# A change to a kernel

A Trainium2 kernel in Tile for eight cores. Each change is traced through the code before it is run; then its result is given, and at the end why.

## The inputs

From the reference program:

~~~python
kernel_name = 'mk_prb_d1_jaxref_r4_85c1eb'
~~~

The reference program's inputs, by name, type and shape, before any split over the cores:

~~~text
L0_attn_x: bfloat16 [4, 512, 512]
L0_attn_w_in: bfloat16 [512, 2320]
L0_attn_conv_w: bfloat16 [1280, 4]
L0_attn_conv_b: bfloat16 [1280]
L0_attn_dt_bias: bfloat16 [16]
L0_attn_A_log: bfloat16 [16]
L0_attn_D: bfloat16 [16]
L0_attn_norm_w: bfloat16 [1024]
L0_attn_w_out: bfloat16 [1024, 512]
L0_ffn_W1: bfloat16 [2048, 512]
L0_ffn_W2: bfloat16 [512, 2048]
L0_ffn_W3: bfloat16 [2048, 512]
~~~

## The kernel

This version passes the check below.

~~~python
import numpy as np
import ml_dtypes
import concourse.bass as bass
from concourse import mybir
ACT = mybir.ActivationFunctionType
ALU = mybir.AluOpType
BF = mybir.dt.bfloat16
F32 = mybir.dt.float32
GROUPS = [list(range(8))]
ALL = ("core_a", "core_b", "hbm")
def input_shard_spec():
    return {
        "L0_attn_x": (("core_a", "core_b"), None, None),
        "L0_ffn_W1": (ALL, None),
        "L0_ffn_W2": (ALL, None),
        "L0_ffn_W3": (ALL, None),
    }
def _hadamard(n):
    h = np.array([[1.0]], dtype=np.float32)
    while h.shape[0] < n:
        h = np.block([[h, h], [h, -h]])
    return h.astype(np.float32)
def kernel(tc, ins, outs):
    nc = tc.nc
    pid = nc.partition_id()
    half = pid & 1
    even = pid & 6
    x_d = ins["L0_attn_x"]
    w_in = ins["L0_attn_w_in"]
    conv_w = ins["L0_attn_conv_w"]
    conv_b = ins["L0_attn_conv_b"]
    dt_bias = ins["L0_attn_dt_bias"]
    A_log = ins["L0_attn_A_log"]
    D_d = ins["L0_attn_D"]
    norm_w = ins["L0_attn_norm_w"]
    w_out = ins["L0_attn_w_out"]
    W1 = ins["L0_ffn_W1"]
    W2 = ins["L0_ffn_W2"]
    W3 = ins["L0_ffn_W3"]
    out = outs[0]
    ti = np.arange(128)
    had = _hadamard(128)
    common = np.concatenate([np.eye(128), ti[:, None] <= ti[None, :], ti[:, None] > ti[None, :], had, -had],
                            axis=1).astype(np.float32)
    tab = np.zeros((8, 128, 642), np.float32)
    tab[:, :, 0:640] = common
    tab[1::2, :, 640:] = 1.0
    tab_d = nc.inline_tensor(tab.reshape(8 * 128, 642).astype(ml_dtypes.bfloat16), "fftab")
    from contextlib import ExitStack
    st = ExitStack()
    with st:
        P1 = st.enter_context(tc.sbuf_pool(name="p1", bufs=1))
        W = st.enter_context(tc.sbuf_pool(name="wk", bufs=3))
        PM = st.enter_context(tc.psum_pool(name="pm", bufs=6))
        PT = st.enter_context(tc.psum_pool(name="pt", bufs=2))
        def sb(shape, dt, name, tag=None):
            return P1.tile(shape, dt, name=name, tag=tag or name)
        def mm_tile():
            return PM.tile([128, 512], F32, name="mm", tag="mm")
        def tr_tile():
            return PT.tile([128, 8, 128], BF, name="tr", tag="tr")
        nc.scalar.preload_act_table_set("natural_log_exp_and_others")
        ENG = mybir.EngineType
        xt = sb([128, 2, 512], BF, "xt")
        nc.sync.dma_start(out=xt[:], in_=x_d[0, bass.ds(half * 256, 256), :].rearrange("(c p) d -> p c d", p=128))
        ctab = sb([128, 642], BF, "ctab")
        nc.sync.dma_start(out=ctab[:], in_=tab_d[bass.ds(pid * 128, 128), :])
        sm = sb([10, 896], BF, "sm")
        nc.scalar.dma_start(out=sm[:, 0:512], in_=conv_w[:, :].rearrange("(b p) k -> b (p k)", p=128))
        nc.scalar.dma_start(out=sm[:, 512:640], in_=conv_b[:].rearrange("(b p) -> b p", p=128))
        xh = sb([4, 512], BF, "xh")
        nc.scalar.dma_start(out=xh[:], in_=x_d[0, bass.ds(half * 252, 4), :])
        dtb = sb([1, 16], BF, "dtb")
        nc.gpsimd.dma_start(out=dtb[:], in_=dt_bias[:].unsqueeze(0))
        alog = sb([128, 16], BF, "alog")
        nc.gpsimd.dma_start(out=alog[:], in_=A_log[:].partition_broadcast(128))
        wi = sb([128, 4, 2320], BF, "wi")
        wv = w_in[:, :].rearrange("(k p) e -> p k e", p=128)
        nc.sync.dma_start(out=wi[:, :, 2048:2320], in_=wv[:, :, 2048:2320])
        w1n = sb([128, 2, 512], BF, "w1n")
        nc.sync.dma_start(out=w1n[:], in_=W1[:, :].rearrange("(b p) d -> p b d", p=128))
        w3n = sb([128, 2, 512], BF, "w3n")
        nc.sync.dma_start(out=w3n[:], in_=W3[:, :].rearrange("(b p) d -> p b d", p=128))
        nc.sync.dma_start(out=wi[:, :, 1024:2048], in_=wv[:, :, 1024:2048])
        w2n = sb([64, 2048], BF, "w2n")
        nc.sync.dma_start(out=w2n[:], in_=W2[:, :])
        nc.sync.dma_start(out=wi[:, :, 0:1024], in_=wv[:, :, 0:1024])
        wo = sb([128, 8, 512], BF, "wo")
        nc.sync.dma_start(out=wo[:], in_=w_out[:, :].rearrange("(b p) d -> p b d", p=128))
        idb = ctab[:, 0:128]
        Tb = ctab[:, 128:256]
        Ub = ctab[:, 256:384]
        Hb = ctab[:, 384:512]
        Hn = ctab[:, 512:640]
        hf = ctab[:, 640:641]
        Ob = sb([1, 128], BF, "Ob")
        nc.gpsimd.memset(Ob[:], 1.0)
        eps = sb([128, 4], F32, "eps")
        nc.gpsimd.memset(eps[:], 1e-5)
        mv = sb([128, 3, 2], F32, "mv")
        nc.gpsimd.memset(mv[:], 1.0)
        Of = sb([128, 128], F32, "Of")
        nc.gpsimd.memset(Of[:], 1.0)
        mhalf = sb([128, 4], F32, "mhalf")
        nc.gpsimd.memset(mhalf[:], -0.5)
        nc.gpsimd.memset(sm[:, 640:896], 0.0)
        nc.gpsimd.dma_start(out=sm[0:8, 640:768], in_=norm_w[:].rearrange("(b p) -> b p", p=128))
        dsm = sb([8, 2], BF, "dsm")
        nc.gpsimd.dma_start(out=dsm[:], in_=D_d[:].rearrange("(b q) -> b q", q=2))
        TUf = sb([128, 256], F32, "TUf")
        nc.gpsimd.tensor_copy(TUf[:], ctab[:, 128:384])
        def hv(ap):
            return ap.rearrange("p (h e) -> p h e", e=64)
        st.enter_context(tc.manual_schedule(engines={ENG.PE, ENG.Activation, ENG.DVE}))
        st6 = sb([128, 3, 6], F32, "st6")
        lnv = sb([128, 3], F32, "lnv")
        rstd = sb([128, 3], F32, "rstd")
        xn = sb([128, 2, 512], BF, "xn")
        xnh = sb([4, 512], BF, "xnh")
        def rstd_of(c, n):
            nc.scalar.activation(lnv[0:n, c:c + 1], mv[0:n, c, 1:2], ACT.Ln, bias=eps[0:n, 0:1])
            nc.scalar.activation(rstd[0:n, c:c + 1], lnv[0:n, c:c + 1], ACT.Exp, scale=-0.5)
        for c in range(2):
            nc.vector.bn_stats(st6[:, c, :], xt[:, c, :])
            nc.vector.bn_aggr(mv[:, c, :], st6[:, c, :])
            rstd_of(c, 128)
        trs = tr_tile()
        tv = trs[:].rearrange("p a b -> p (a b)")
        cwv = sm[:, 0:512].rearrange("b (p k) -> b k p", k=4)
        for k in range(4):
            nc.tensor.transpose(tv[:, k * 10:(k + 1) * 10], cwv[:, k, :], idb[0:10, 0:10])
        nc.tensor.transpose(tv[:, 40:50], sm[:, 512:640], idb[0:10, 0:10])
        cwp = sb([128, 10, 4, 2], BF, "cwp")
        cbc = sb([128, 10], F32, "cbc")
        xnT = sb([128, 4, 260], BF, "xnT")
        trx = []
        for c in range(2):
            nc.vector.tensor_scalar(xn[:, c, :], xt[:, c, :], mv[:, c, 0:1], rstd[:, c:c + 1],
                                    ALU.subtract, ALU.mult)
            if c == 0:
                nc.vector.tensor_copy(cwp[:], tv[:, 0:40].rearrange("p (k b) -> p b k", k=4).unsqueeze(3)
                                      .to_broadcast([128, 10, 4, 2]))
                nc.vector.tensor_copy(cbc[:], tv[:, 40:50])
            tr = tr_tile()
            for k in range(4):
                nc.tensor.transpose(tr[:, k, :], xn[:, c, k * 128:(k + 1) * 128], idb)
            trx.append(tr)
        nc.vector.tensor_copy(xnT[:, :, 4:132], trx[0][:, 0:4, :])
        nc.scalar.copy(xnT[:, :, 132:260], trx[1][:, 0:4, :])
        nc.vector.bn_stats(st6[0:4, 2, :], xh[:])
        nc.vector.bn_aggr(mv[0:4, 2, :], st6[0:4, 2, :])
        A128 = sb([128, 16], F32, "A128")
        nc.scalar.activation(A128[:], alog[:], ACT.Exp)
        psm = mm_tile()
        for c in range(2):
            o = psm[:, c * 16:(c + 1) * 16]
            for k in range(4):
                nc.tensor.matmul(o, lhsT=xnT[:, k, 4 + c * 128:132 + c * 128], rhs=wi[:, k, 2304:2320],
                                 start=(k == 0), stop=False)
            nc.tensor.matmul(o, lhsT=Ob[0:1, :], rhs=dtb[0:1, :], start=False, stop=True)
        dtr = sb([128, 32], F32, "dtr")
        nc.vector.tensor_copy(dtr[:], psm[:, 0:32])
        dab = sb([128, 32], F32, "dab")
        nc.scalar.activation(dab[:], dtr[:], ACT.Abs)
        nc.scalar.activation(dab[:], dab[:], ACT.Exp, scale=-1.0)
        nc.scalar.activation(dab[:], dab[:], ACT.Ln, bias=1.0)
        rstd_of(2, 4)
        rh = sb([4, 1], F32, "rh")
        mine = sb([128, 3, 1024], BF, "mine")
        wa = [sb([128, 8, 1024], BF, "wa%d" % i) for i in range(3)]
        w1a, w3a, w2a = wa
        w2v = w2a[:].rearrange("p r (j d) -> p r j d", d=64)
        xp = sb([128, 10, 260], BF, "xp")
        diag = sb([128, 10, 4, 128], BF, "diag")
        def wprep(i):
            src = (w1n, w3n)[i]
            tr = tr_tile()
            for k in range(4):
                for b in range(2):
                    nc.tensor.transpose(tr[:, 2 * k + b, :], src[:, b, k * 128:(k + 1) * 128], idb)
            return tr[:].rearrange("p a b -> p (a b)")
        def proj(b):
            pm = mm_tile()
            for k in range(4):
                nc.tensor.matmul(pm[:, 0:260], lhsT=wi[:, k, 1024 + b * 128:1152 + b * 128], rhs=xnT[:, k, :],
                                 start=(k == 0), stop=(k == 3))
            nc.vector.tensor_copy(xp[:, b, :], pm[:, 0:260])
        def mkdiag(b0, n):
            m = 4 * n
            nc.vector.tensor_tensor(
                diag[:, b0:b0 + n, :, :].rearrange("p b k (e t) -> p (b k) e t", t=2),
                idb.rearrange("p (e t) -> p e t", t=2).unsqueeze(1).to_broadcast([128, m, 64, 2]),
                cwp[:, b0:b0 + n, :, :].rearrange("p b k t -> p (b k) t").unsqueeze(2).to_broadcast([128, m, 64, 2]),
                ALU.mult)
        t1 = wprep(0)
        nc.scalar.copy(mine[:, 0, :], t1)
        dt = sb([128, 2, 16], F32, "dt")
        dtf = dt[:].rearrange("p c h -> p (c h)")
        nc.vector.scalar_tensor_tensor(dtf, dtr[:], 0.0, dab[:], ALU.max, ALU.add)
        dtA = sb([128, 2, 16], F32, "dtA")
        nc.vector.scalar_tensor_tensor(dtA[:], dt[:], -1.0,
                                       A128[:].unsqueeze(1).to_broadcast([128, 2, 16]), ALU.mult, ALU.mult)
        dtAf = dtA[:].rearrange("p c h -> p (c h)")
        dtAp = sb([128, 32, 2], BF, "dtAp")
        nc.vector.tensor_copy(dtAp[:], dtAf.unsqueeze(2).to_broadcast([128, 32, 2]))
        nc.vector.tensor_tensor(rh[:], rstd[0:4, 2:3], hf[0:4, :], ALU.mult)
        nc.vector.tensor_scalar(xnh[:], xh[:], mv[0:4, 2, 0:1], rh[:], ALU.subtract, ALU.mult)
        tr = tr_tile()
        for k in range(4):
            nc.tensor.transpose(tr[:, k, 0:4], xnh[:, k * 128:(k + 1) * 128], idb[0:4, 0:4])
        nc.vector.tensor_copy(xnT[:, :, 0:4], tr[:, 0:4, 0:4])
        R = sb([128, 2, 16, 128], BF, "R")
        Lm = sb([128, 2, 16, 128], BF, "Lm")
        def mkR(c, h0, n):
            nc.vector.tensor_tensor(
                R[:, c, h0:h0 + n, :].rearrange("p h (e t) -> p h e t", t=2),
                Tb.rearrange("p (e t) -> p e t", t=2).unsqueeze(1).to_broadcast([128, n, 64, 2]),
                dtAp[:, c * 16 + h0:c * 16 + h0 + n, :].unsqueeze(2).to_broadcast([128, n, 64, 2]), ALU.mult)
        def expL(c, g):
            pm = mm_tile()
            nc.tensor.matmul(pm[:], lhsT=Ub, rhs=R[:, c, 4 * g:4 * g + 4, :].rearrange("p h l -> p (h l)"),
                             start=True, stop=True)
            nc.scalar.activation(Lm[:, c, 4 * g:4 * g + 4, :].rearrange("p h l -> p (h l)"), pm[:], ACT.Exp)
        dec = sb([128, 96], F32, "dec")
        cdec = dec[:, 32:64].rearrange("p (c h) -> p c h", c=2)
        El = dec[:, 64:96].rearrange("p (c h) -> p c h", c=2)
        mkR(0, 0, 8)
        nc.tensor.matmul(psm[:, 32:64], lhsT=TUf[:, 128:256], rhs=dtAf, start=True, stop=True)
        nc.tensor.matmul(psm[:, 64:96], lhsT=Of[:], rhs=dtAf, start=True, stop=True)
        nc.tensor.matmul(psm[:, 96:128], lhsT=TUf[:, 0:128], rhs=dtAf, start=True, stop=True)
        nc.scalar.activation(dec[:], psm[:, 32:128], ACT.Exp)
        mkR(0, 8, 8)
        proj(8)
        expL(0, 0)
        expL(0, 1)
        proj(9)
        mkR(1, 0, 8)
        expL(0, 2)
        expL(0, 3)
        mkR(1, 8, 8)
        proj(0)
        expL(1, 0)
        expL(1, 1)
        mkdiag(8, 2)
        proj(1)
        expL(1, 2)
        expL(1, 3)
        mkdiag(0, 2)
        t3 = wprep(1)
        nc.scalar.copy(mine[:, 1, :], t3)
        proj(2)
        dtp = sb([128, 32, 2], BF, "dtp")
        nc.vector.tensor_copy(dtp[:], dtf.unsqueeze(2).to_broadcast([128, 32, 2]))
        ddp = sb([128, 32, 2], BF, "ddp")
        nc.vector.tensor_tensor(ddp[:], dec[:, 0:32].unsqueeze(2).to_broadcast([128, 32, 2]),
                                dtf.unsqueeze(2).to_broadcast([128, 32, 2]), ALU.mult)
        proj(3)
        mkdiag(2, 3)
        proj(4)
        proj(5)
        mkdiag(5, 3)
        xc = sb([128, 10, 256], BF, "xc")
        def conv(b):
            pm = mm_tile()
            for k in range(4):
                nc.tensor.matmul(pm[:, 0:256], lhsT=diag[:, b, k, :], rhs=xp[:, b, 1 + k:257 + k],
                                 start=(k == 0), stop=(k == 3))
            nc.scalar.activation(xc[:, b, :], pm[:, 0:256], ACT.Silu, bias=cbc[:, b:b + 1])
        zs = sb([128, 2, 1024], BF, "zs")
        def zproj(c, j):
            pm = mm_tile()
            for k in range(4):
                nc.tensor.matmul(pm[:], lhsT=xnT[:, k, 4 + c * 128:132 + c * 128],
                                 rhs=wi[:, k, j * 512:(j + 1) * 512], start=(k == 0), stop=(k == 3))
            nc.scalar.activation(zs[:, c, j * 512:(j + 1) * 512], pm[:], ACT.Silu)
        Xt = sb([128, 2, 1024], BF, "Xt")
        Xd = sb([128, 2, 1024], BF, "Xd")
        Xdd = sb([128, 2, 1024], BF, "Xdd")
        stf = sb([128, 1024], F32, "stf")
        tmp = sb([128, 1024], F32, "tmp")
        sout = sb([128, 1024], BF, "sout")
        def xtok(j):
            tr = tr_tile()
            for c in range(2):
                for b in range(4):
                    nc.tensor.transpose(tr[:, 4 * c + b, :], xc[:, 4 * j + b, c * 128:(c + 1) * 128], idb)
            nc.scalar.copy(Xt[:, :, j * 512:(j + 1) * 512], tr[:].rearrange("p (c b) e -> p c (b e)", c=2))
        def scale_tok(dst, j, f):
            for c in range(2):
                js = slice(j * 512, (j + 1) * 512)
                nc.vector.tensor_tensor(
                    dst[:, c, js].rearrange("p (h e t) -> p h e t", h=8, t=2),
                    Xt[:, c, js].rearrange("p (h e t) -> p h e t", h=8, t=2),
                    f[:, c * 16 + 8 * j:c * 16 + 8 * j + 8, :].unsqueeze(2).to_broadcast([128, 8, 32, 2]), ALU.mult)
        def state(j):
            js = slice(j * 512, (j + 1) * 512)
            pa = mm_tile()
            nc.tensor.matmul(pa[:], lhsT=Btok[:, 0, :], rhs=Xdd[:, 0, js], start=True, stop=True)
            pb = mm_tile()
            nc.tensor.matmul(pb[:], lhsT=Btok[:, 1, :], rhs=Xdd[:, 1, js], start=True, stop=True)
            nc.scalar.copy(stf[:, js], pa[:])
            nc.vector.tensor_tensor(hv(tmp[:, js]), hv(pa[:]),
                                    cdec[:, 1, 8 * j:8 * j + 8].unsqueeze(2).to_broadcast([128, 8, 64]), ALU.mult)
            nc.vector.tensor_tensor(sout[:, js], tmp[:, js], pb[:], ALU.add)
        nc.vector.tensor_copy(sm[0:8, 768:896].rearrange("b (q e) -> b q e", q=2),
                              dsm[:].unsqueeze(2).to_broadcast([8, 2, 64]))
        tr = tr_tile()
        tv = tr[:].rearrange("p a b -> p (a b)")
        for k in range(2):
            nc.tensor.transpose(tv[:, k * 10:10 + k * 10], sm[:, 640 + k * 128:768 + k * 128], idb[0:10, 0:10])
        nwD = sb([128, 20], F32, "nwD")
        nc.vector.tensor_copy(nwD[:], tv[:, 0:20])
        dgD = sb([128, 8, 128], BF, "dgD")
        for b in range(8):
            nc.gpsimd.tensor_scalar(dgD[:, b, :], idb, nwD[:, 10 + b:11 + b], None, ALU.mult)
        for b in range(8):
            nc.gpsimd.tensor_scalar(wo[:, b, :], wo[:, b, :], nwD[:, b:b + 1], None, ALU.mult)
        rr = sb([128, 2, 512], BF, "rr")
        nc.gpsimd.tensor_tensor(rr[:], xt[:], xn[:], ALU.add)
        conv(8)
        proj(6)
        conv(9)
        proj(7)
        conv(0)
        pg = mm_tile()
        for c in range(2):
            nc.tensor.matmul(pg[:, c * 128:(c + 1) * 128], lhsT=xc[:, 8, c * 128:(c + 1) * 128],
                             rhs=xc[:, 9, c * 128:(c + 1) * 128], start=True, stop=True)
        Gm = sb([128, 2, 128], BF, "Gm")
        nc.vector.tensor_tensor(Gm[:], pg[:, 0:256].rearrange("p (c l) -> p c l", c=2),
                                Tb.unsqueeze(1).to_broadcast([128, 2, 128]), ALU.mult)
        conv(1)
        conv(2)
        conv(3)
        Btok = sb([128, 2, 128], BF, "Btok")
        tr = tr_tile()
        for c in range(2):
            nc.tensor.transpose(tr[:, c, :], xc[:, 8, c * 128:(c + 1) * 128], idb)
        nc.vector.tensor_copy(Btok[:], tr[:, 0:2, :])
        conv(4)
        xtok(0)
        conv(5)
        scale_tok(Xdd, 0, ddp)
        conv(6)
        conv(7)
        state(0)
        zproj(0, 0)
        xtok(1)
        scale_tok(Xdd, 1, ddp)
        zproj(0, 1)
        tr = tr_tile()
        trv = tr[:].rearrange("p a b -> p (a b)")
        for j in range(16):
            nc.tensor.transpose(trv[:, j * 64:(j + 1) * 64], w2n[:, j * 128:(j + 1) * 128], idb[0:64, 0:64])
        w2t = sb([128, 1024], BF, "w2t")
        nc.scalar.copy(w2t[:], trv)
        zproj(1, 0)
        state(1)
        sh = sb([128, 8, 1024], BF, "sh")
        with tc.collective(replica_groups=GROUPS, shared_outs=[sh[:]], sems=1, stream="s") as cc:
            inc = cc.remote_dma_broadcast_einops(sh[:], sout[:], remote_sem=cc.sems[0], repeat="R p f -> S p R f")
            cc.wait_inc(cc.sems[0], inc, acquire=[sh[:]])
        zproj(1, 1)
        ta = sb([128, 1024], BF, "ta")
        tb = sb([128, 1024], BF, "tb")
        for g in range(2):
            pm = mm_tile()
            nc.tensor.matmul(pm[:], lhsT=Hb, rhs=w2t[:, 0:512], start=True, stop=False)
            nc.tensor.matmul(pm[:], lhsT=(Hb, Hn)[g], rhs=w2t[:, 512:1024], start=False, stop=True)
            nc.scalar.activation(ta[:, g * 512:(g + 1) * 512], pm[:], ACT.Copy, scale=float(1.0 / np.sqrt(2048.0)))
        scale_tok(Xd, 0, dtp)
        scale_tok(Xd, 1, dtp)
        for src, dst, s in ((ta[:], tb[:], 256), (tb[:], ta[:], 128), (ta[:], mine[:, 2, :], 64)):
            n = 1024 // (2 * s)
            sv = src.rearrange("p (n t s) -> p n t s", n=n, t=2)
            dv = dst.rearrange("p (n t s) -> p n t s", n=n, t=2)
            nc.vector.tensor_tensor(dv[:, :, 0, :], sv[:, :, 0, :], sv[:, :, 1, :], ALU.add)
            nc.vector.tensor_tensor(dv[:, :, 1, :], sv[:, :, 0, :], sv[:, :, 1, :], ALU.subtract)
        with tc.collective(replica_groups=GROUPS, shared_outs=[w[:] for w in wa], sems=3, stream="w") as cc:
            incs = [cc.remote_dma_broadcast_einops(wa[i][:], mine[:, i, :], remote_sem=cc.sems[i],
                                                   repeat="R p f -> S p R f") for i in range(3)]
            for i in range(3):
                cc.wait_inc(cc.sems[i], incs[i], acquire=[wa[i][:]])
        hT = sb([128, 16, 256], BF, "hT", "R")
        def ffn_up(r):
            pg1 = mm_tile()
            pu = mm_tile()
            for pp, w in ((pg1, w1a), (pu, w3a)):
                for i in range(2):
                    for k in range(4):
                        nc.tensor.matmul(pp[:, i * 256:(i + 1) * 256],
                                         lhsT=w[:, r, k * 256 + i * 128:k * 256 + i * 128 + 128],
                                         rhs=xnT[:, k, 4:260], start=(k == 0), stop=(k == 3))
            sg = W.tile([128, 512], BF, name="sg", tag="sg")
            nc.scalar.activation(sg[:], pg1[:], ACT.Silu)
            nc.vector.tensor_tensor(hT[:, 2 * r:2 * r + 2, :].rearrange("p a b -> p (a b)"), pu[:], sg[:], ALU.mult)
        for c in range(2):
            ffn_up(c)
            nc.vector.tensor_tensor(Lm[:, c, :, :], Lm[:, c, :, :],
                                    Gm[:, c, :].unsqueeze(1).to_broadcast([128, 16, 128]), ALU.mult)
        ffn_up(2)
        S0 = sb([128, 1024], BF, "S0")
        S1 = sb([128, 1024], BF, "S1")
        nc.vector.tensor_scalar(S0[:], sh[:, bass.ds(even, 1), :].rearrange("p a f -> p (a f)"), hf[:], None, ALU.mult)
        nc.vector.tensor_tensor(hv(tmp[:]), hv(S0[:]), cdec[:, 0, :].unsqueeze(2).to_broadcast([128, 16, 64]), ALU.mult)
        nc.vector.tensor_tensor(S1[:], tmp[:], stf[:], ALU.add)
        y = sb([128, 2, 1024], BF, "y", "w2n")
        t = sb([128, 2, 1024], BF, "t", "Xt")
        ssq = sb([128, 2], F32, "ssq")
        rs2 = sb([128, 2], F32, "rs2")
        junk = sb([128, 1024], BF, "junk", "ta")
        yT = sb([128, 8, 256], BF, "yT", "Xdd")
        def yoff(c, j):
            js = slice(j * 512, (j + 1) * 512)
            pm = mm_tile()
            nc.tensor.matmul(pm[:], lhsT=xc[:, 9, c * 128:(c + 1) * 128], rhs=(S0, S1)[c][:, js],
                             start=True, stop=True)
            nc.vector.tensor_tensor(hv(t[:, c, js]), hv(pm[:]),
                                    El[:, c, 8 * j:8 * j + 8].unsqueeze(2).to_broadcast([128, 8, 64]), ALU.mult)
        def yloc(c, j):
            pm = mm_tile()
            for b in range(4):
                nc.tensor.matmul(pm[:, b * 128:(b + 1) * 128], lhsT=xc[:, 4 * j + b, c * 128:(c + 1) * 128],
                                 rhs=dgD[:, 4 * j + b, :], start=(b == 0), stop=False)
            for h in range(8):
                hh = 8 * j + h
                nc.tensor.matmul(pm[:, h * 64:(h + 1) * 64], lhsT=Lm[:, c, hh, :],
                                 rhs=Xd[:, c, hh * 64:(hh + 1) * 64], start=False, stop=False)
            return pm
        def yadd(c, j, pm):
            js = slice(j * 512, (j + 1) * 512)
            nc.tensor.matmul(pm[:], lhsT=idb, rhs=t[:, c, js], start=False, stop=True)
            nc.vector.tensor_tensor(y[:, c, js], pm[:], zs[:, c, js], ALU.mult)
        def ynorm(c):
            nc.scalar.activation(junk[:], y[:, c, :], ACT.Square, accum_out=ssq[:, c:c + 1])
            nc.vector.scalar_tensor_tensor(ssq[:, c:c + 1], ssq[:, c:c + 1], 1.0 / 1024.0, eps[:, 0:1],
                                           ALU.mult, ALU.add)
            nc.gpsimd.tensor_tensor(rs2[:, c:c + 1], ssq[:, c:c + 1], mhalf[:, 0:1], ALU.pow)
        def ytr(c):
            nc.vector.tensor_scalar(y[:, c, :], y[:, c, :], rs2[:, c:c + 1], None, ALU.mult)
            tr = tr_tile()
            for b in range(8):
                nc.tensor.transpose(tr[:, b, :], y[:, c, b * 128:(b + 1) * 128], idb)
            nc.scalar.copy(yT[:, :, c * 128:(c + 1) * 128], tr[:])
        yoff(0, 0)
        yoff(0, 1)
        ya = yloc(0, 0)
        yb = yloc(0, 1)
        ffn_up(3)
        yadd(0, 0, ya)
        yadd(0, 1, yb)
        ynorm(0)
        yoff(1, 0)
        yoff(1, 1)
        ya = yloc(1, 0)
        yb = yloc(1, 1)
        ffn_up(4)
        yadd(1, 0, ya)
        yadd(1, 1, yb)
        ynorm(1)
        ffn_up(5)
        ytr(0)
        ffn_up(6)
        ytr(1)
        ffn_up(7)
        oo = sb([128, 2, 512], BF, "oo")
        ev = sb([128, 2, 8, 512], BF, "ev", "sh")
        for c in range(2):
            cs = slice(c * 128, (c + 1) * 128)
            pm = mm_tile()
            for b in range(8):
                nc.tensor.matmul(pm[:], lhsT=yT[:, b, cs], rhs=wo[:, b, :], start=(b == 0), stop=False)
            for b in range(16):
                nc.tensor.matmul(pm[:], lhsT=hT[:, b, cs], rhs=w2v[:, :, b, :], start=False, stop=(b == 15))
            nc.vector.tensor_tensor(oo[:, c, :], pm[:], rr[:, c, :], ALU.add)
        with tc.collective(replica_groups=GROUPS, shared_outs=[ev[:]], sems=2, stream="o") as cc:
            incs = [cc.remote_dma_broadcast_einops(ev[:, c, :, :], oo[:, c, :], remote_sem=cc.sems[c],
                                                   repeat="R p f -> S p R f") for c in range(2)]
            for c in range(2):
                cc.wait_inc(cc.sems[c], incs[c], acquire=[ev[:, c, :, :]])
        ov = out[:, :, :].rearrange("b (h c p) d -> p c (b h) d", h=2, c=2, p=128)
        for c in range(2):
            nc.sync.dma_start(out=ov[:, c], in_=ev[:, c, :, :])
~~~

## The check

Each version is built for the chip and then run in the instruction-level simulator with its race detector on. The run must end, and the outputs must be finite and agree with the reference within bounds. A version can fail by a data race, a semaphore race, a deadlock, NaN or inf, wrong values, a read of memory that it has not written, or a refusal by the build. The simulator fills memory that was never written with NaN and refuses most reads of bytes that still belong to an earlier tile. Tile gives a tile its slot at its first write; tiles of one tag take their slots in the order in which the code first writes them, while other ready work may be reordered; a deadlock over slots is found when the kernel is built.

## Change 1, to the kernel above

~~~diff
--- before.py
+++ after.py
@@ -95,6 +95,8 @@
         hf = ctab[:, 640:641]
         Ob = sb([1, 128], BF, "Ob")
         nc.gpsimd.memset(Ob[:], 1.0)
+        wrm = sb([128, 128], BF, "wrm")
+        nc.gpsimd.memset(wrm[:], 0.0)
         eps = sb([128, 4], F32, "eps")
         nc.gpsimd.memset(eps[:], 1e-5)
         mv = sb([128, 3, 2], F32, "mv")
@@ -109,9 +111,15 @@
         nc.gpsimd.dma_start(out=dsm[:], in_=D_d[:].rearrange("(b q) -> b q", q=2))
         TUf = sb([128, 256], F32, "TUf")
         nc.gpsimd.tensor_copy(TUf[:], ctab[:, 128:384])
+        nc.gpsimd.tensor_copy(sm[0:8, 768:896].rearrange("b (q e) -> b q e", q=2),
+                              dsm[:].unsqueeze(2).to_broadcast([8, 2, 64]))
         def hv(ap):
             return ap.rearrange("p (h e) -> p h e", e=64)
         st.enter_context(tc.manual_schedule(engines={ENG.PE, ENG.Activation, ENG.DVE}))
+        wps = mm_tile()
+        def warm(n):
+            for _ in range(n):
+                nc.tensor.matmul(wps[:, 0:128], lhsT=wrm[:], rhs=wrm[:], start=True, stop=True)
         st6 = sb([128, 3, 6], F32, "st6")
         lnv = sb([128, 3], F32, "lnv")
         rstd = sb([128, 3], F32, "rstd")
@@ -124,6 +132,7 @@
             nc.vector.bn_stats(st6[:, c, :], xt[:, c, :])
             nc.vector.bn_aggr(mv[:, c, :], st6[:, c, :])
             rstd_of(c, 128)
+        warm(16)
         trs = tr_tile()
         tv = trs[:].rearrange("p a b -> p (a b)")
         cwv = sm[:, 0:512].rearrange("b (p k) -> b k p", k=4)
@@ -131,7 +140,8 @@
             nc.tensor.transpose(tv[:, k * 10:(k + 1) * 10], cwv[:, k, :], idb[0:10, 0:10])
         nc.tensor.transpose(tv[:, 40:50], sm[:, 512:640], idb[0:10, 0:10])
         cwp = sb([128, 10, 4, 2], BF, "cwp")
-        cbc = sb([128, 10], F32, "cbc")
+        cbc = sb([128, 50], F32, "cbc")
+        warm(10)
         xnT = sb([128, 4, 260], BF, "xnT")
         trx = []
         for c in range(2):
@@ -140,17 +150,18 @@
             if c == 0:
                 nc.vector.tensor_copy(cwp[:], tv[:, 0:40].rearrange("p (k b) -> p b k", k=4).unsqueeze(3)
                                       .to_broadcast([128, 10, 4, 2]))
-                nc.vector.tensor_copy(cbc[:], tv[:, 40:50])
+                nc.vector.tensor_copy(cbc[:], tv[:, 0:50])
             tr = tr_tile()
             for k in range(4):
                 nc.tensor.transpose(tr[:, k, :], xn[:, c, k * 128:(k + 1) * 128], idb)
             trx.append(tr)
+        A128 = sb([128, 16], F32, "A128")
+        nc.scalar.activation(A128[:], alog[:], ACT.Exp)
         nc.vector.tensor_copy(xnT[:, :, 4:132], trx[0][:, 0:4, :])
         nc.scalar.copy(xnT[:, :, 132:260], trx[1][:, 0:4, :])
         nc.vector.bn_stats(st6[0:4, 2, :], xh[:])
         nc.vector.bn_aggr(mv[0:4, 2, :], st6[0:4, 2, :])
-        A128 = sb([128, 16], F32, "A128")
-        nc.scalar.activation(A128[:], alog[:], ACT.Exp)
+        rstd_of(2, 4)
         psm = mm_tile()
         for c in range(2):
             o = psm[:, c * 16:(c + 1) * 16]
@@ -164,8 +175,9 @@
         nc.scalar.activation(dab[:], dtr[:], ACT.Abs)
         nc.scalar.activation(dab[:], dab[:], ACT.Exp, scale=-1.0)
         nc.scalar.activation(dab[:], dab[:], ACT.Ln, bias=1.0)
-        rstd_of(2, 4)
         rh = sb([4, 1], F32, "rh")
+        nc.vector.tensor_tensor(rh[:], rstd[0:4, 2:3], hf[0:4, :], ALU.mult)
+        nc.vector.tensor_scalar(xnh[:], xh[:], mv[0:4, 2, 0:1], rh[:], ALU.subtract, ALU.mult)
         mine = sb([128, 3, 1024], BF, "mine")
         wa = [sb([128, 8, 1024], BF, "wa%d" % i) for i in range(3)]
         w1a, w3a, w2a = wa
@@ -179,12 +191,12 @@
                 for b in range(2):
                     nc.tensor.transpose(tr[:, 2 * k + b, :], src[:, b, k * 128:(k + 1) * 128], idb)
             return tr[:].rearrange("p a b -> p (a b)")
-        def proj(b):
+        def proj(b, act=False):
             pm = mm_tile()
             for k in range(4):
                 nc.tensor.matmul(pm[:, 0:260], lhsT=wi[:, k, 1024 + b * 128:1152 + b * 128], rhs=xnT[:, k, :],
                                  start=(k == 0), stop=(k == 3))
-            nc.vector.tensor_copy(xp[:, b, :], pm[:, 0:260])
+            (nc.scalar.copy if act else nc.vector.tensor_copy)(xp[:, b, :], pm[:, 0:260])
         def mkdiag(b0, n):
             m = 4 * n
             nc.vector.tensor_tensor(
@@ -194,6 +206,10 @@
                 ALU.mult)
         t1 = wprep(0)
         nc.scalar.copy(mine[:, 0, :], t1)
+        tr = tr_tile()
+        for k in range(4):
+            nc.tensor.transpose(tr[:, k, 0:4], xnh[:, k * 128:(k + 1) * 128], idb[0:4, 0:4])
+        nc.vector.tensor_copy(xnT[:, :, 0:4], tr[:, 0:4, 0:4])
         dt = sb([128, 2, 16], F32, "dt")
         dtf = dt[:].rearrange("p c h -> p (c h)")
         nc.vector.scalar_tensor_tensor(dtf, dtr[:], 0.0, dab[:], ALU.max, ALU.add)
@@ -203,12 +219,6 @@
         dtAf = dtA[:].rearrange("p c h -> p (c h)")
         dtAp = sb([128, 32, 2], BF, "dtAp")
         nc.vector.tensor_copy(dtAp[:], dtAf.unsqueeze(2).to_broadcast([128, 32, 2]))
-        nc.vector.tensor_tensor(rh[:], rstd[0:4, 2:3], hf[0:4, :], ALU.mult)
-        nc.vector.tensor_scalar(xnh[:], xh[:], mv[0:4, 2, 0:1], rh[:], ALU.subtract, ALU.mult)
-        tr = tr_tile()
-        for k in range(4):
-            nc.tensor.transpose(tr[:, k, 0:4], xnh[:, k * 128:(k + 1) * 128], idb[0:4, 0:4])
-        nc.vector.tensor_copy(xnT[:, :, 0:4], tr[:, 0:4, 0:4])
         R = sb([128, 2, 16, 128], BF, "R")
         Lm = sb([128, 2, 16, 128], BF, "Lm")
         def mkR(c, h0, n):
@@ -225,47 +235,59 @@
         cdec = dec[:, 32:64].rearrange("p (c h) -> p c h", c=2)
         El = dec[:, 64:96].rearrange("p (c h) -> p c h", c=2)
         mkR(0, 0, 8)
+        proj(8)
         nc.tensor.matmul(psm[:, 32:64], lhsT=TUf[:, 128:256], rhs=dtAf, start=True, stop=True)
         nc.tensor.matmul(psm[:, 64:96], lhsT=Of[:], rhs=dtAf, start=True, stop=True)
         nc.tensor.matmul(psm[:, 96:128], lhsT=TUf[:, 0:128], rhs=dtAf, start=True, stop=True)
         nc.scalar.activation(dec[:], psm[:, 32:128], ACT.Exp)
         mkR(0, 8, 8)
-        proj(8)
         expL(0, 0)
         expL(0, 1)
+        trn = tr_tile()
+        tvn = trn[:].rearrange("p a b -> p (a b)")
+        for k in range(2):
+            nc.tensor.transpose(tvn[:, k * 10:10 + k * 10], sm[:, 640 + k * 128:768 + k * 128], idb[0:10, 0:10])
+        nwD = sb([128, 20], F32, "nwD")
+        mkR(1, 0, 8)
+        nc.vector.tensor_copy(nwD[:], tvn[:, 0:20])
         proj(9)
-        mkR(1, 0, 8)
         expL(0, 2)
         expL(0, 3)
         mkR(1, 8, 8)
         proj(0)
+        mkdiag(8, 2)
         expL(1, 0)
         expL(1, 1)
-        mkdiag(8, 2)
         proj(1)
         expL(1, 2)
         expL(1, 3)
         mkdiag(0, 2)
+        for b in range(4, 8):
+            for k in range(4):
+                nc.gpsimd.tensor_scalar(diag[:, b, k, :], idb, cbc[:, k * 10 + b:k * 10 + b + 1], None, ALU.mult)
+        proj(2, True)
         t3 = wprep(1)
-        nc.scalar.copy(mine[:, 1, :], t3)
-        proj(2)
+        proj(3, True)
+        mkdiag(2, 2)
         dtp = sb([128, 32, 2], BF, "dtp")
         nc.vector.tensor_copy(dtp[:], dtf.unsqueeze(2).to_broadcast([128, 32, 2]))
         ddp = sb([128, 32, 2], BF, "ddp")
         nc.vector.tensor_tensor(ddp[:], dec[:, 0:32].unsqueeze(2).to_broadcast([128, 32, 2]),
                                 dtf.unsqueeze(2).to_broadcast([128, 32, 2]), ALU.mult)
-        proj(3)
-        mkdiag(2, 3)
-        proj(4)
-        proj(5)
-        mkdiag(5, 3)
         xc = sb([128, 10, 256], BF, "xc")
         def conv(b):
             pm = mm_tile()
             for k in range(4):
                 nc.tensor.matmul(pm[:, 0:256], lhsT=diag[:, b, k, :], rhs=xp[:, b, 1 + k:257 + k],
                                  start=(k == 0), stop=(k == 3))
-            nc.scalar.activation(xc[:, b, :], pm[:, 0:256], ACT.Silu, bias=cbc[:, b:b + 1])
+            nc.scalar.activation(xc[:, b, :], pm[:, 0:256], ACT.Silu, bias=cbc[:, 40 + b:41 + b])
+        dgD = sb([128, 8, 128], BF, "dgD")
+        for b in range(8):
+            nc.gpsimd.tensor_scalar(dgD[:, b, :], idb, nwD[:, 10 + b:11 + b], None, ALU.mult)
+        for b in range(8):
+            nc.gpsimd.tensor_scalar(wo[:, b, :], wo[:, b, :], nwD[:, b:b + 1], None, ALU.mult)
+        rr = sb([128, 2, 512], BF, "rr")
+        nc.gpsimd.tensor_tensor(rr[:], xt[:], xn[:], ALU.add)
         zs = sb([128, 2, 1024], BF, "zs")
         def zproj(c, j):
             pm = mm_tile()
@@ -302,41 +324,38 @@
             nc.vector.tensor_tensor(hv(tmp[:, js]), hv(pa[:]),
                                     cdec[:, 1, 8 * j:8 * j + 8].unsqueeze(2).to_broadcast([128, 8, 64]), ALU.mult)
             nc.vector.tensor_tensor(sout[:, js], tmp[:, js], pb[:], ALU.add)
-        nc.vector.tensor_copy(sm[0:8, 768:896].rearrange("b (q e) -> b q e", q=2),
-                              dsm[:].unsqueeze(2).to_broadcast([8, 2, 64]))
-        tr = tr_tile()
-        tv = tr[:].rearrange("p a b -> p (a b)")
-        for k in range(2):
-            nc.tensor.transpose(tv[:, k * 10:10 + k * 10], sm[:, 640 + k * 128:768 + k * 128], idb[0:10, 0:10])
-        nwD = sb([128, 20], F32, "nwD")
-        nc.vector.tensor_copy(nwD[:], tv[:, 0:20])
-        dgD = sb([128, 8, 128], BF, "dgD")
-        for b in range(8):
-            nc.gpsimd.tensor_scalar(dgD[:, b, :], idb, nwD[:, 10 + b:11 + b], None, ALU.mult)
-        for b in range(8):
-            nc.gpsimd.tensor_scalar(wo[:, b, :], wo[:, b, :], nwD[:, b:b + 1], None, ALU.mult)
-        rr = sb([128, 2, 512], BF, "rr")
-        nc.gpsimd.tensor_tensor(rr[:], xt[:], xn[:], ALU.add)
         conv(8)
+        proj(4)
+        conv(9)
+        proj(5)
+        conv(0)
         proj(6)
-        conv(9)
-        proj(7)
-        conv(0)
         pg = mm_tile()
         for c in range(2):
             nc.tensor.matmul(pg[:, c * 128:(c + 1) * 128], lhsT=xc[:, 8, c * 128:(c + 1) * 128],
                              rhs=xc[:, 9, c * 128:(c + 1) * 128], start=True, stop=True)
+        conv(1)
+        proj(7)
+        conv(2)
+        Btok = sb([128, 2, 128], BF, "Btok")
+        tr = tr_tile()
+        for c in range(2):
+            nc.tensor.transpose(tr[:, c, :], xc[:, 8, c * 128:(c + 1) * 128], idb)
+        conv(3)
+        nc.scalar.copy(mine[:, 1, :], t3)
+        with tc.collective(replica_groups=GROUPS, shared_outs=[w[:] for w in wa[0:2]], sems=2, stream="w") as cc:
+            incs = [cc.remote_dma_broadcast_einops(wa[i][:], mine[:, i, :], remote_sem=cc.sems[i],
+                                                   repeat="R p f -> S p R f") for i in range(2)]
+            for i in range(2):
+                cc.wait_inc(cc.sems[i], incs[i], acquire=[wa[i][:]])
         Gm = sb([128, 2, 128], BF, "Gm")
         nc.vector.tensor_tensor(Gm[:], pg[:, 0:256].rearrange("p (c l) -> p c l", c=2),
                                 Tb.unsqueeze(1).to_broadcast([128, 2, 128]), ALU.mult)
-        conv(1)
-        conv(2)
-        conv(3)
-        Btok = sb([128, 2, 128], BF, "Btok")
-        tr = tr_tile()
-        for c in range(2):
-            nc.tensor.transpose(tr[:, c, :], xc[:, 8, c * 128:(c + 1) * 128], idb)
         nc.vector.tensor_copy(Btok[:], tr[:, 0:2, :])
+        def mkM(c):
+            nc.vector.tensor_tensor(Lm[:, c, :, :], Lm[:, c, :, :],
+                                    Gm[:, c, :].unsqueeze(1).to_broadcast([128, 16, 128]), ALU.mult)
+        mkM(0)
         conv(4)
         xtok(0)
         conv(5)
@@ -346,6 +365,7 @@
         state(0)
         zproj(0, 0)
         xtok(1)
+        scale_tok(Xd, 0, dtp)
         scale_tok(Xdd, 1, ddp)
         zproj(0, 1)
         tr = tr_tile()
@@ -368,19 +388,8 @@
             nc.tensor.matmul(pm[:], lhsT=Hb, rhs=w2t[:, 0:512], start=True, stop=False)
             nc.tensor.matmul(pm[:], lhsT=(Hb, Hn)[g], rhs=w2t[:, 512:1024], start=False, stop=True)
             nc.scalar.activation(ta[:, g * 512:(g + 1) * 512], pm[:], ACT.Copy, scale=float(1.0 / np.sqrt(2048.0)))
-        scale_tok(Xd, 0, dtp)
+        mkM(1)
         scale_tok(Xd, 1, dtp)
-        for src, dst, s in ((ta[:], tb[:], 256), (tb[:], ta[:], 128), (ta[:], mine[:, 2, :], 64)):
-            n = 1024 // (2 * s)
-            sv = src.rearrange("p (n t s) -> p n t s", n=n, t=2)
-            dv = dst.rearrange("p (n t s) -> p n t s", n=n, t=2)
-            nc.vector.tensor_tensor(dv[:, :, 0, :], sv[:, :, 0, :], sv[:, :, 1, :], ALU.add)
-            nc.vector.tensor_tensor(dv[:, :, 1, :], sv[:, :, 0, :], sv[:, :, 1, :], ALU.subtract)
-        with tc.collective(replica_groups=GROUPS, shared_outs=[w[:] for w in wa], sems=3, stream="w") as cc:
-            incs = [cc.remote_dma_broadcast_einops(wa[i][:], mine[:, i, :], remote_sem=cc.sems[i],
-                                                   repeat="R p f -> S p R f") for i in range(3)]
-            for i in range(3):
-                cc.wait_inc(cc.sems[i], incs[i], acquire=[wa[i][:]])
         hT = sb([128, 16, 256], BF, "hT", "R")
         def ffn_up(r):
             pg1 = mm_tile()
@@ -394,11 +403,20 @@
             sg = W.tile([128, 512], BF, name="sg", tag="sg")
             nc.scalar.activation(sg[:], pg1[:], ACT.Silu)
             nc.vector.tensor_tensor(hT[:, 2 * r:2 * r + 2, :].rearrange("p a b -> p (a b)"), pu[:], sg[:], ALU.mult)
-        for c in range(2):
-            ffn_up(c)
-            nc.vector.tensor_tensor(Lm[:, c, :, :], Lm[:, c, :, :],
-                                    Gm[:, c, :].unsqueeze(1).to_broadcast([128, 16, 128]), ALU.mult)
+        ffn_up(0)
+        ffn_up(1)
+        for src, dst, s in ((ta[:], tb[:], 256), (tb[:], ta[:], 128), (ta[:], mine[:, 2, :], 64)):
+            n = 1024 // (2 * s)
+            sv = src.rearrange("p (n t s) -> p n t s", n=n, t=2)
+            dv = dst.rearrange("p (n t s) -> p n t s", n=n, t=2)
+            nc.vector.tensor_tensor(dv[:, :, 0, :], sv[:, :, 0, :], sv[:, :, 1, :], ALU.add)
+            nc.vector.tensor_tensor(dv[:, :, 1, :], sv[:, :, 0, :], sv[:, :, 1, :], ALU.subtract)
+        with tc.collective(replica_groups=GROUPS, shared_outs=[w2a[:]], sems=1, stream="w2") as cc:
+            inc = cc.remote_dma_broadcast_einops(w2a[:], mine[:, 2, :], remote_sem=cc.sems[0],
+                                                 repeat="R p f -> S p R f")
+            cc.wait_inc(cc.sems[0], inc, acquire=[w2a[:]])
         ffn_up(2)
+        ffn_up(3)
         S0 = sb([128, 1024], BF, "S0")
         S1 = sb([128, 1024], BF, "S1")
         nc.vector.tensor_scalar(S0[:], sh[:, bass.ds(even, 1), :].rearrange("p a f -> p (a f)"), hf[:], None, ALU.mult)
@@ -436,8 +454,9 @@
             nc.vector.scalar_tensor_tensor(ssq[:, c:c + 1], ssq[:, c:c + 1], 1.0 / 1024.0, eps[:, 0:1],
                                            ALU.mult, ALU.add)
             nc.gpsimd.tensor_tensor(rs2[:, c:c + 1], ssq[:, c:c + 1], mhalf[:, 0:1], ALU.pow)
+        def yscale(c):
+            nc.vector.tensor_scalar(y[:, c, :], y[:, c, :], rs2[:, c:c + 1], None, ALU.mult)
         def ytr(c):
-            nc.vector.tensor_scalar(y[:, c, :], y[:, c, :], rs2[:, c:c + 1], None, ALU.mult)
             tr = tr_tile()
             for b in range(8):
                 nc.tensor.transpose(tr[:, b, :], y[:, c, b * 128:(b + 1) * 128], idb)
@@ -446,23 +465,24 @@
         yoff(0, 1)
         ya = yloc(0, 0)
         yb = yloc(0, 1)
-        ffn_up(3)
+        ffn_up(4)
         yadd(0, 0, ya)
         yadd(0, 1, yb)
-        ynorm(0)
         yoff(1, 0)
         yoff(1, 1)
+        ynorm(0)
         ya = yloc(1, 0)
         yb = yloc(1, 1)
-        ffn_up(4)
+        yscale(0)
+        ffn_up(5)
         yadd(1, 0, ya)
         yadd(1, 1, yb)
+        ytr(0)
         ynorm(1)
-        ffn_up(5)
-        ytr(0)
+        yscale(1)
         ffn_up(6)
+        ffn_up(7)
         ytr(1)
-        ffn_up(7)
         oo = sb([128, 2, 512], BF, "oo")
         ev = sb([128, 2, 8, 512], BF, "ev", "sh")
         for c in range(2):
~~~

### Trace

1. The diff by hunk.
 - `wrm` [128,128] BF is added and zeroed on GpSimd.
 - The D broadcast into `sm[0:8, 768:896]` moves from DVE to GpSimd. `wps` (tag "mm") and `warm` are added.
 - `warm(16)` and `warm(10)` are called; `cbc` grows from 10 to 50 columns.
 - `A128`, `rstd_of(2, 4)`, `rh`, `xnh` and the halo transpose move earlier.
 - `proj` gains an ACT copy; `proj(8)` moves earlier; `nwD` moves earlier through `trn` (tag "tr").
 - `diag` blocks 4 to 7 move to GpSimd; the `conv` bias becomes `cbc[:, 40 + b:41 + b]`; `dgD`, `wo` and `rr` move earlier.
 - The `proj`/`conv` interleave changes, `t3` is copied late, and `Gm`/`Btok` are read later.
 - The weight collective splits into "w" (2 semaphores) and "w2" (1 semaphore).
 - `mkM`, `scale_tok(Xd, 0, dtp)`, the butterfly, the `ffn_up` calls and the `yscale`/`ytr` calls are reordered.

2. Warm-up. `nc.gpsimd.memset(wrm[:], 0.0)` fills all 128x128 before any read, so no NaN enters. Each matmul writes `wps[:, 0:128]`, 512 B of one 2 KiB bank, with `start=True`. Does it clear another group's bits? The Trainium skill states that a first matmul clears bits only in its own bank and the quadrants written. `wps` has its own slot, so `psm` is unaffected. There is no reader; the last access is a PE matmul of `warm(10)`, so the slot's release needs only PE progress.

3. The `sm` tail. GpSimd memsets columns 640:896 on 10 rows, a DMA writes 640:768 on rows 0 to 7, and the new copy writes 768:896 on rows 0 to 7 from `dsm`, which its DMA filled. The last two are disjoint, and both overlap the memset, which Tile tracks. Rows 8 and 9 stay zero. The `trn` transposes read `sm[:, 640:768]` and `sm[:, 768:896]`, fully written. GpSimd touches only SBUF here.

4. `cbc`. The transposes write `tv[:, 0:40]` as k*10+b and `tv[:, 40:50]` as the bias; all 50 columns exist before `nc.vector.tensor_copy(cbc[:], tv[:, 0:50])`. Bias for b=0 is column 40, for b=9 column 49. The GpSimd weight column is `k * 10 + b`: b=4,k=0 gives 4; b=5,k=2 gives 25; b=7,k=3 gives 37. These match `cwp`'s "(k b)" order. Operands are bf16 SBUF with an fp32 [128,1] scalar, the form `dgD` also uses; nothing is in PSUM.

5. Coverage of `diag` and `xp`. `mkdiag(8,2)`, `(0,2)` and `(2,2)` give 8, 9, 0, 1, 2, 3; GpSimd gives 4 to 7. Ten blocks, none twice. Projections are 8, 9, 0, 1, 2, 3, then 4, 5, 6, 7; `proj(4)` to `proj(7)` precede `conv(4)` to `conv(7)`. Could `conv` read a block another engine is still writing? It reads the tile `diag`, whose write by GpSimd is a tracked dependency.

6. Halo. `rh` needs `rstd[0:4, 2:3]`, now from `rstd_of(2, 4)` after `bn_aggr`. ACT runs it after the `xnT` copy of `trx[1]`; DVE reaches `bn_aggr` without needing that ACT result. `xnT[:, :, 0:4]` is written before `proj(8)`. The `psm` matmuls read only columns 4 onward. No cycle.

7. The "tr" tag, two slots. First-write order: trs, trx0, trx1, wprep0, halo, trn, t3, Btok, xtok0, xtok1, w2, ytr0, ytr1. Does the long-lived `t3` lock the tag? trx1 waits for the `cwp`/`cbc` copies; wprep0 for the DVE copy of trx0; halo for the ACT copy of trx1; trn and t3 for `mine[:, 0]` and the halo copy, in either order; Btok for the `nwD` copy, which is in DVE before `proj(9)`. xtok0 needs t3's slot, freed by `nc.scalar.copy(mine[:, 1, :], t3)`, or Btok's. That ACT copy stands after conv(3)'s Silu, whose matmuls precede xtok0 on PE. xtok1 needs the Btok copy, which follows `Gm`, which needs `pg`, already issued. The chain always points backwards.

8. The "mm" tag, six slots. Early: wps, psm, proj8, expL(0,0), expL(0,1), proj9. expL(0,2) takes wps's slot or any freed one; `dec` frees psm ahead of expL(0,0) on ACT, and needs PE matmuls that follow only proj8. Middle: `pg` is held through conv1, proj7, conv2, conv3, five tiles in all, then conv4. The DVE copy of proj7 stands before `Gm`, so `Gm` is reached. Last: yoff, yoff, ya, yb, pg1, pu fill six; yoff(1,0) and yoff(1,1) use the first two slots, freed by `t` products already ahead on DVE.

9. `psm` order after moving `proj(8)`. `psm[:, 32:64]` opens with `start=True` and clears the bank's bits, but the groups on 0:32 are closed and 32:64, 64:96 and 96:128 never accumulate over two matmuls. The DVE read `dtr` precedes these writes through `dtAf`, so there is no bank collision.

10. Collectives. "w" sends `mine[:, 0]` and `mine[:, 1]`, both written on ACT before it, into `wa0`/`wa1`; semaphores 0 and 1, one per in-flight transfer. "w2" sends `mine[:, 2]` after all three butterfly stages into `w2a`. Can a peer write a buffer too early? Neither `wa` nor `w2a` has an earlier tenant. `ffn_up(0)` follows "w"; the only reader of `w2v` is the final matmul, after "w2". The order w, s, w2, o is the same on all eight cores, and no send depends on a wait that follows it: the butterfly behind `ffn_up(1)` needs only "w", whose sends need nothing later. Semaphores total 2+1+1+2 = 6, as with 1+3+2. How the builder maps a fourth stream name is not printed.

11. Moved DVE work. `mkM(0)` reads `Lm[:, 0]` after expL(0,0..3) and `Gm`; `mkM(1)` follows, and the former multiply in the `ffn_up` loop is gone, so each half is multiplied once. `scale_tok(Xd, 0, dtp)` follows `xtok(0)`. The butterfly uses `ta` after both g halves; `junk` under tag "ta" is first written in `ynorm(0)`, later. `t` under "Xt" starts after `scale_tok(Xd, 1, dtp)`. `hT` under "R" starts after every expL.

12. The tail. `ffn_up` runs for 0, 1, 2, 3, 4, 5, 6, 7, once each. `yscale(0)` follows `ynorm(0)` and `yscale(1)` follows `ynorm(1)`; `ytr(0)` and `ytr(1)` follow their scales. Could the PE-ACT-DVE chain close? `yscale(1)` needs Square on ACT, which follows the `ytr(0)` copy, whose transposes need `yscale(0)`, ahead on DVE. It ends there. `yscale` writes `y[:, c]` after Square and GpSimd's `pow`, ordered through `rs2`.

13. Space. Growth is 256 B for `wrm` and 160 B for `cbc`. The per-partition total comes to about 206,050 B (`wa` 49,152, `wi` 18,560, `sh` 16,384, `diag` 10,240, and the rest) plus under 1 KiB of rounding, against about 208 KiB. The margin is over 5 KiB. PSUM stays 6+2 banks.

14. Weighing. No fault was found. The riskiest new access is `t3`, held in one of two "tr" slots over eight convolution and projection steps; it is closed by `nc.scalar.copy(mine[:, 1, :], t3)` standing before `xtok(0)`. The remaining uncertainty is the builder's handling of the extra stream. The forecast is a pass.

Verdict before the run: it passes the check (chance of passing: 88 in 100).

### Result

The version passed the check.

## Why change 1 passed

A near version read memory that it had not written, or went out of bounds:

~~~text
concourse.bass_interp.WorkerFailure: Worker process crashed during simulation: 1 (exit code 1), 2 (exit code 1), 3 (exit code 1), 4 (exit code 1), 5 (exit code 1), 6 (exit code 1), 7 (exit code 1), 8 (exit code 1)
Worker 1 raised RuntimeError: Attempt to read data for sbuf tensor wa0_252 (id: 38) accessed memory that's uninitialized
(The other workers' errors are in this exception's `raised`, and on stderr.)
~~~

From that version to this one:

~~~diff
--- before.py
+++ after.py
@@ -344,4 +344,9 @@
         conv(3)
         nc.scalar.copy(mine[:, 1, :], t3)
+        with tc.collective(replica_groups=GROUPS, shared_outs=[w[:] for w in wa[0:2]], sems=2, stream="w") as cc:
+            incs = [cc.remote_dma_broadcast_einops(wa[i][:], mine[:, i, :], remote_sem=cc.sems[i],
+                                                   repeat="R p f -> S p R f") for i in range(2)]
+            for i in range(2):
+                cc.wait_inc(cc.sems[i], incs[i], acquire=[wa[i][:]])
         Gm = sb([128, 2, 128], BF, "Gm")
         nc.vector.tensor_tensor(Gm[:], pg[:, 0:256].rearrange("p (c l) -> p c l", c=2),
@@ -407,9 +412,8 @@
             nc.vector.tensor_tensor(dv[:, :, 0, :], sv[:, :, 0, :], sv[:, :, 1, :], ALU.add)
             nc.vector.tensor_tensor(dv[:, :, 1, :], sv[:, :, 0, :], sv[:, :, 1, :], ALU.subtract)
-        with tc.collective(replica_groups=GROUPS, shared_outs=[w[:] for w in wa], sems=3, stream="w") as cc:
-            incs = [cc.remote_dma_broadcast_einops(wa[i][:], mine[:, i, :], remote_sem=cc.sems[i],
-                                                   repeat="R p f -> S p R f") for i in range(3)]
-            for i in range(3):
-                cc.wait_inc(cc.sems[i], incs[i], acquire=[wa[i][:]])
+        with tc.collective(replica_groups=GROUPS, shared_outs=[w2a[:]], sems=1, stream="w2") as cc:
+            inc = cc.remote_dma_broadcast_einops(w2a[:], mine[:, 2, :], remote_sem=cc.sems[0],
+                                                 repeat="R p f -> S p R f")
+            cc.wait_inc(cc.sems[0], inc, acquire=[w2a[:]])
         ffn_up(2)
         ffn_up(3)
~~~

The easiest place to break is `ffn_up(0)`. Its `w[:, r, k * 256 + i * 128:...]` reads `w1a`, which is `wa[0]`, and only a collective fills that tile.

The change moves `ffn_up(0)` and `ffn_up(1)` ahead of the butterfly that produces `mine[:, 2, :]`. A single three-way collective placed after the butterfly is therefore too late for `wa[0]` and `wa[1]`. The near version did that. Its message names `wa0_252` as uninitialized, which fits the first matmul of `ffn_up(0)`; the message names no instruction, so that reader is likely.

This version sends `mine[:, 0, :]` and `mine[:, 1, :]` right after `nc.scalar.copy(mine[:, 1, :], t3)`, and declares `cc.wait_inc(cc.sems[i], incs[i], acquire=[wa[i][:]])` before any `ffn_up`. The deciding rule is a settled fact from the tools' source: `wait_inc` holds this core's later accesses of the acquired buffers. A read written earlier in the code gets no wait.

`w2a` may come late, because `w2v` is read only in the final matmuls, after the "w2" collective. In the kernel before the change, the one weight collective stood above the `ffn_up` loop.

On a chip. No chip run of this version is shown, and a pass in the simulator leaves that open.

The trace in hindsight. The forecast was right. Step 10 decided it: "`ffn_up(0)` follows "w"" and "the only reader of `w2v` is the final matmul" are the two facts; the near version's message turns on the first, and the second lets `w2a` come late. Step 14 nevertheless ranked `t3` as the riskiest access.

Step 14 is false in "over eight convolution and projection steps". Between `wprep(1)` and `nc.scalar.copy(mine[:, 1, :], t3)` stand `proj` 3, 4, 5, 6, 7 and `conv` 8, 9, 0, 1, 2, 3, which is eleven. The slot order in step 7 still holds. Step 1 is also false in "`Gm`/`Btok` are read later": `Gm` is written later, after `conv(3)`, but read earlier, by `mkM(0)`, and `Btok` is still first read by `state(0)`.

Step 10 left open how the builder maps a fourth stream name; the pass settles that it is accepted. The other counts hold, the space sum included: 206,044 B against "about 206,050 B".

To carry over. When consumers of a collective's buffers are moved above the code that feeds one of its sends, check buffer by buffer that the send and the `wait_inc` acquiring it are still written before the first read.
